# A change to a kernel

A Trainium2 kernel in raw Bass. Each change is traced through the code before it is run; then its result is given, and at the end why.

## The inputs

The reference program's inputs, by name, type and shape:

~~~text
x: float32 [100000, 128]
src: int32 [50000]
dst: int32 [50000]
edge_attr_16: float32 [50000, 16]
edge_weight: float32 [50000]
L0_gnn_lin_w: float32 [3, 128, 128]
L0_gnn_edge_w1: float32 [3, 16, 128]
L0_gnn_edge_b1: float32 [3, 128]
L0_gnn_edge_w2: float32 [3, 128, 128]
L0_gnn_edge_b2: float32 [3, 128]
L0_gnn_bias: float32 [3, 128]
L0_gnn_ln_w: float32 [3, 128]
L0_gnn_ln_b: float32 [3, 128]
L1_gnn_W: float32 [128, 128]
~~~

## The kernel

This version passes the check below. Parts that the changes do not touch are left out, as marked.

~~~python
import concourse.bass as bass
from concourse import mybir
from contextlib import ExitStack
N = 100000
E = 50000
D = 128
DE = 16
LAYERS = 3
P = 128
GT = 4
GROUPS = -(-E // (P * GT))
ITERS = GROUPS // 2
TILES = GROUPS * GT
EP = TILES * P
GE = GT * P
DUMP = N + 1
ROWS_OUT = DUMP + GE
# ... lines 18 to 29 stand in the diff
        self.credit = 2 * per if credit is None else credit
    def done(self, n, k=None):
        return n * self.per + (self.credit + (self.per if k is None else k))
    def free(self, n):
        return n * self.per + (self.credit - self.per)
def gnn(nc, t):
# ... lines 36 to 38 left out
    with ctx:
        def sb(name, shape, dt=f32):
            return ctx.enter_context(nc.sbuf_tensor(name, shape, dt))
        def ps(name):
            return ctx.enter_context(nc.psum_tensor(name, [P, GE], f32))
        def sem(name):
            return ctx.enter_context(nc.semaphore(name))
# ... lines 46 to 63 left out
        deg_b = sb("deg_b", [P, TILES])
        dis_b = sb("dis_b", [P, TILES])
# ... lines 66 to 74 left out
        src_a = sb("src_a", [P, TILES], i32)
        dst_a = sb("dst_a", [P, TILES], i32)
# ... lines 77 to 80 left out
        tmp_a = tmp_b
        src_f = sb("src_f", [P, TILES])
        cols = sb("cols", [P, TILES * 4])
        cols_out = sb("cols_out", [P, TILES * 4])
        own = sb("own", [P, 2 * TILES])
        src_row_idx = sb("src_row_idx", [P, TILES], i32)
        x1_idx = sb("x1_idx", [P, TILES], i32)
        add_idx = sb("add_idx", [P, TILES], i32)
        earlier = sb("earlier", [P, TILES])
        before = sb("before", [P, GT * GE])
# ... lines 91 to 93 left out
        first_v = sb("first_v", [TQ, GT * D])
        attr_s = sb("attr_s", [P, EP // 8])
        root_s = sb("root_s", [P, EP // 8])
        y, ho, x1, v_in, zz = (root_s[:, k * 2 * GE:(k + 1) * 2 * GE] for k in range(5))
# ... lines 98 to 104 stand in the diff
        stage_idx3 = sb("stage_idx3", [P, 2 * GT], i32)
        stage_row = sb("stage_row", [P, 2 * 2 * GT])
        stage_cols = sb("stage_cols", [P, 2 * 4 * GT])
        gat = sb("gat", [P, 2 * GE])
        rows = sb("rows", [P, 2 * GE], i32)
        rows_src = sb("rows_src", [P, 2 * GE], i32)
        attr = sb("attr", [DE + 1, 2 * GE])
# ... lines 112 to 115 left out
        xd = sb("xd", [P, 2 * GE])
# ... lines 117 to 131 left out
        def dram(name, shape, dt=f32):
            return nc.dram_tensor(name, shape, dt, kind="Internal").ap()
        node_tab = dram("node_tab", (N, 2))
        attr_d = dram("attr_d", (DE + 1, EP))
        rank3_d = dram("rank3_d", (3, EP))
# ... lines 137 to 148 stand in the diff
        seam_flat = sem("seam_flat")
        seam_down = sem("seam_down")
        edge_ready = sem("edge_ready")
        edge_stored = sem("edge_stored")
# ... lines 153 to 159 left out
        own_in = [sem("own_in0"), sem("own_in1")]
        own_kept = Count(sem("own_kept"))
        x_in = [sem("x_in0"), sem("x_in1")]
        x_based = Count(sem("x_based"))
        base_out = [sem("base_out0"), sem("base_out1")]
        dup_rows = [sem("dup_rows0"), sem("dup_rows1")]
        dup_done = Count(sem("dup_done"))
        idx_ready = sem("idx_ready")
        staged = sem("staged")
        gathered = [sem("gathered0"), sem("gathered1")]
        xd_in = [sem("xd_in0"), sem("xd_in1")]
        x1_out = [sem("x1_out0"), sem("x1_out1")]
# ... lines 172 to 175 left out
        var_ready = sem("var_ready")
        root_ready = sem("root_ready")
# ... lines 178 to 181 left out
        normed = Count(sem("normed"))
# ... lines 183 to 198 left out
        x1_ready = Count(sem("x1_ready"))
# ... lines 200 to 205 left out
        added = sem("added")
# ... lines 207 to 211 left out
        c_ready = Count(sem("c_ready"))
        def G(l, i, q):
            return i * 2 + (GROUPS * l + q)
        def cut(buf, q, b, w=P):
            return buf[:, (q * GT + b) * w:(q * GT + b + 1) * w]
        def part(buf, q, w=GE):
            return buf[:, q * w:(q + 1) * w]
        def shift(i, q, d):
            if isinstance(i, int) and not 0 <= i * 2 + q + d < GROUPS:
                return None
            return i + (q + d) // 2, (q + d) % 2
# ... lines 223 to 231 left out
        def _(sp):
# ... lines 233 to 264 left out
            for l in range(2):
                sp.dma_start(h_tab[l][0:1, :], zeros[0:1, 0:D]).then_inc(stored[l], 16)
            sp.dma_start(v_tab[0:1, :], zeros[0:1, 0:D]).then_inc(v_zeroed, 16)
            sp.wait_ge(edge_ready, 1)
            for dst, src in ((rank3_d[0], goes_on_b), (rank3_d[1], bias_row_b), (rank3_d[2], b2_row_b),
                             (attr_d[DE], root_b), (dis_d, dis_b), (head_d, head_b)):
                sp.dma_start(dst.rearrange("(p c) -> p c", c=TILES), src[:, :]).then_inc(edge_stored, 16)
            sp.wait_ge(edge_stored, 16 * 6)
            for j in range(DE):
                sp.dma_start(root_s[j * 8:(j + 1) * 8, :],
                             attr_d[DE].rearrange("(c r) -> c r", c=8)).then_inc(attr_loaded, 16)
            sp.dma_start(dis_t[:, :].rearrange("t (j p) -> t j p", j=GT),
                         dis_d.rearrange("(j t p) -> t j p", j=GT, p=P)).then_inc(turned_loaded, 16)
            with nc.allow_non_contiguous_dma(reason="one head row for each tile"):
# ... lines 279 to 307 stand in the diff
            def load_attr(l, i, q):
                sp.wait_ge(R_done.sem, R_done.free(G(l, i, q)))
                sp.dma_start(part(attr, q), attr_d[:, bass.ds(i * (-2 * GE) + (GROUPS - 1 - q) * GE, GE)]
                             ).then_inc(attr_in[q], 16)
            def load_rows(l, i, q):
                at = i * (-2 * GE) + (GROUPS - 1 - q) * GE
                n = G(l, i, q)
                sp.wait_ge(eq_ready.sem, eq_ready.free(n))
                sp.dma_start(part(rows, q), t["dst_row"][0:1, bass.ds(at, GE)]
# ... lines 317 to 332 stand in the diff
                             first_v[:, j * D:(j + 1) * D]).then_inc(firsts_out, 16)
            sp.wait_ge(firsts_out, 16 * GT)
            with sp.Fori(0, ITERS) as i:
                for q in range(2):
                    n = i * 2 + q
                    at = n * GE
                    sp.wait_ge(eqs_ready.sem, eqs_ready.free(n))
                    sp.wait_ge(M_done.sem, M_done.free(n))
                    sp.dma_start(part(rows, q), t["dst_row"][0:1, bass.ds(at, GE)]
                                 .broadcast_to([P, GE])).then_inc(v_loaded[q], 16)
                    sp.dma_start(part(rows_src, q), t["src_row"][0:1, bass.ds(at, GE)]
                                 .broadcast_to([P, GE])).then_inc(v_loaded[q], 16)
# ... lines 345 to 348 left out
        def _(pool):
            steps = [0]
            def hold(s, value):
                if isinstance(value, int):
                    pool.wait_ge(s, value)
                    return
                r = pool.to_reg(value)
                pool.wait_ge(credits_, 1)
                pool.wait_ge(s, r)
            def peeled(body):
                body(0, True)
                with pool.Fori(1, ITERS) as i:
                    body(i, False)
# ... lines 362 to 367 left out
            node_bound = pool.to_reg(N - 1)
            tab_bound = pool.to_reg(EP)
            out_bound = pool.to_reg(ROWS_OUT - 1)
# ... lines 371 to 374 left out
            def fill_node_tab(i, first):
                for q in range(2):
# ... lines 377 to 379 left out
                    pool.tensor_copy(part(stage_row, q, 2 * GT),
                                     node_row_b[:, bass.ds((i * 2 + q) * (2 * GT), 2 * GT)]).then_inc(staged, 1)
                    hold(staged, i * 2 + (q + 1))
                    for b in range(GT):
                        pool.indirect_dma_start(
                            node_tab[:, :], bass.IndirectOffsetOnAxis(ap=cut(stage_idx, q, b, 1), axis=0),
                            cut(stage_row, q, b, 2), None, bounds_check=node_bound,
                            oob_is_err=False).then_inc(tab_free[q], 16)
# ... lines 388 to 476 stand in the diff
            pool.wait_ge(v_zeroed, 16)
            for j in range(GT):
                pool.indirect_dma_start(
                    first_v[:, j * D:(j + 1) * D], None, v_tab[:, :],
# ... lines 481 to 500 stand in the diff
            v = nc.vector
            chain = [0]
            def link(ins):
                chain[0] += 1
                ins.then_inc(dve_step, 1)
                dve.wait_ge(dve_step, chain[0])
            for c in (sum_var, sum_root, row_var, row_root, own_kept, x_based, dup_done, normed, g_ready, T_done, hT_ready, R_done, rT_ready,
# ... lines 508 to 538 left out
            v.engine_nop().then_inc(var_ready, 1)
            dve.wait_ge(root_ready, 1)
            link(v.reciprocal(dis_b[:, :], root_b[:, :]))
            v.tensor_tensor(goes_on_b[:, :], tail_b[:, :], tile1, ALU.is_gt)
            v.tensor_tensor(tmp_b[:, :], head_b[:, :], tile0, ALU.max)
            link(v.tensor_tensor(b2_row_b[:, :], tail_b[:, :], tile1, ALU.min))
            link(v.scalar_tensor_tensor(b2_row_b[:, :], b2_row_b[:, :], 1.0, tmp_b[:, :], ALU.add, ALU.subtract))
            v.tensor_tensor(b2_row_b[:, :], b2_row_b[:, :], root_b[:, :], ALU.mult)
            link(v.tensor_scalar(bias_row_b[:, :], goes_on_b[:, :], -1.0, 1.0, ALU.mult, ALU.add))
# ... lines 548 to 559 stand in the diff
            v.tensor_copy(co[:, :, 3], ew_a[:, :])
            link(v.tensor_tensor(is_head_a[:, :], dst_a[:, :], dst_a_prev[:, :], ALU.not_equal))
            link(v.tensor_copy(co[:, :, 1], is_head_a[:, :]))
            v.memset(co[0:1, :, 1], 1.0)
            link(v.scalar_tensor_tensor(tmp_a[:, :], dst_a[:, :], -float(SKIP), is_head_a[:, :], ALU.add, ALU.mult))
            link(v.tensor_scalar(x1_idx[:, :], tmp_a[:, :], float(SKIP), None, ALU.add))
# ... lines 566 to 571 left out
            v.tensor_tensor(attr_s[:, :], attr_s[:, :], root_s[:, :], ALU.mult).then_inc(attr_scaled, 1)
            L2 = slice((LAYERS - 1) * D, LAYERS * D)
            link(v.bn_stats(stats[:, 0:6], last_bias[:, :]))
            link(v.bn_aggr(mv[:, 0:2], stats[:, 0:6]))
            v.engine_nop().then_inc(var_ready, 1)
            dve.wait_ge(root_ready, 2)
            link(v.reciprocal(sc[:, 0:1], sc[:, 2:3]))
# ... lines 579 to 600 stand in the diff
                    dve.wait_ge(dup_rows[q], i * 16 + 16)
                    dve.wait_ge(dup_done.sem, dup_done.done(n) - 1)
                    for b in range(GT):
                        ins = v.scalar_tensor_tensor(
                            junk[:, b * GE:(b + 1) * GE], part(rows_src, q), src_f[:, bass.ds(n * GT + b, 1)],
# ... lines 606 to 624 stand in the diff
                LW = slice(l * D, (l + 1) * D)
                K = (14, 8, 16)[l]
                turn = [None, 0, 0]
                def mark(ins):
                    if turn[0] is None:
                        chain[0] += 1
                        value = chain[0]
                    else:
                        turn[2] += 1
                        value = turn[0] * K + (chain[0] - turn[1] * K + turn[2])
# ... lines 635 to 638 left out
                def step(ins, alone=False):
                    after(mark(ins), alone)
                def settle(s, value, alone=True):
                    if alone and not isinstance(value, int):
                        value = dve.to_reg(value)
                        dve.wait_ge(credits_, 1)
                    dve.wait_ge(s, value)
# ... lines 646 to 649 left out
                def scalars(i, q, c):
                    return cols[:, bass.ds(i * (-8 * GT) + (GROUPS - 1 - q) * (4 * GT), 4 * GT)].rearrange(
                        "p (b k) -> p b k", k=4)[:, :, c]
                def col(buf, q, b, c, w):
                    at = (q * GT + b) * w + c
# ... lines 655 to 659 left out
                def row_vars(q, value):
                    after(value, alone=True)
                    r = part(rmv, q, 2 * GT).rearrange("p (b k) -> p b k", k=2)
                    for b in range(GT):
                        ins = v.bn_aggr(r[:, b, :], rstats[:, 6 * b:6 * b + 6])
                    ins.then_inc(row_var.sem, 1)
                def row_scales(q, at, done, extra):
                    r = part(rmv, q, 2 * GT).rearrange("p (b k) -> p b k", k=2)
                    s2 = part(rsc, q, 2 * GT).rearrange("p (b k) -> p b k", k=2)
# ... lines 669 to 675 stand in the diff
                    dve.wait_ge(g_ready.sem, g_ready.free(G(l, i, q)))
                    dve.wait_ge(gathered[q], i * (16 * GT) + 16 * GT)
                    return row_stats(gat, q)
                def columns(i, q):
                    return mark(v.tensor_copy(part(stage_cols, q, 4 * GT),
                                              cols[:, bass.ds(i * (-8 * GT) + (GROUPS - 1 - q) * (4 * GT), 4 * GT)]))
                def equal(i, q, bs):
                    n = G(l, i, q)
                    if bs[0] == GT - 1:
                        dve.wait_ge(rows_in[q], i * 16 + (16 * (ITERS * l + 1)))
                        dve.wait_ge(U_done.sem, U_done.free(n))
# ... lines 687 to 691 left out
                def join(i, q):
                    n = G(l, i, q)
                    dve.wait_ge(zr_ready.sem, zr_ready.done(G(l - 1, i, q)))
                    for b in reversed(range(GT)):
                        zb = z[:, b * P:(b + 1) * P]
                        ins = v.scalar_tensor_tensor(cut(z2, q, b), psH[:, b * P:(b + 1) * P],
                                                     col(stage_cols, q, b, 3, 4), zb, ALU.mult, ALU.add)
                    ins.then_inc(z_ready.sem, 1)
                def take(i, q, s):
                    b = GT - 1 - s
                    dve.wait_ge(U_done.sem, U_done.done(G(l, i, q), s + 1))
                    v.tensor_copy(carry[0:1, LW], sums(q, b, 1)).then_inc(carried.sem, 1)
                    v.bn_stats(stats[:, 6 * b:6 * b + 6], sums(q, b)).then_inc(stat_done.sem, 1)
                def sum_vars(i, q):
# ... lines 706 to 710 left out
                    dve.wait_ge(act_done.sem, act_done.free(n))
                    v.tensor_tensor(scs(q)[:, :, 0], mvs(q)[:, :, 1], scalars(i, q, 2), ALU.mult
                                    ).then_inc(sum_var.sem, 1)
                def scale1(i, q):
                    dve.wait_ge(sum_root.sem, sum_root.done(G(l, i, q)))
# ... lines 716 to 718 left out
                def scale3(i, q):
                    v.scalar_tensor_tensor(scs(q)[:, :, 1], mvs(q)[:, :, 0], -1.0, scs(q)[:, :, 0],
                                           ALU.mult, ALU.mult).then_inc(y_ready.sem, 1)
                def centred(i, q):
                    for b in range(GT):
                        ins = v.scalar_tensor_tensor(cut(y, q, b), sums(q, b), col(mv, q, b, 0, 2),
                                                     ln_w[:, LW], ALU.subtract, ALU.mult)
                    ins.then_inc(U_free.sem, 1)
                def affine(i, q):
                    dve.wait_ge(U_free.sem, U_free.done(i * 2 + q))
                    for b in range(GT):
                        ins = v.scalar_tensor_tensor(cut(y, q, b), cut(y, q, b), col(sc, q, b, 0, 2),
# ... lines 731 to 737 stand in the diff
                    this, before, nx, rows3 = (shift(i, q, d) for d in (0, -1, 1, 3))
                    rows3 = rows3 if first else None
                    if nx:
                        value = columns(*nx)
                    if before:
                        value = scale1(*before)
# ... lines 744 to 747 left out
                    if before:
                        value = scale2(*before)
# ... lines 750 to 774 left out
                    if last and before:
                        after(x_value, alone=True)
                        r_value = row_stats(x1, before[1])
                    if this:
# ... lines 779 to 785 stand in the diff
                def body(i, lo):
                    turn[:] = [i, lo, 0] if lo is not None else [None, 0, 0]
                    for q in range(2):
                        one(i, q)
                    if lo is not None:
# ... lines 791 to 796 stand in the diff
                    n = i * 2 + q
                    dve.wait_ge(m_ready.sem, m_ready.free(n))
                    v.tensor_copy(part(stage_cols, q, 4 * GT),
                                  cols_out[:, bass.ds(n * (4 * GT), 4 * GT)]).then_inc(dve_step, 1)
                    dve.wait_ge(dve_step, n + (start + 1))
                    dve.wait_ge(v_loaded[q], i * 48 + 48)
                    dve.wait_ge(C_done.sem, C_done.free(n))
# ... lines 804 to 811 left out
        def _(act):
            a = nc.scalar
            act.wait_ge(credits_, 1)
            act.wait_ge(pool_step, 1)
            act.wait_ge(var_ready, 1)
# ... lines 817 to 829 stand in the diff
            def second(buf, q, c):
                return part(buf, q, 2 * GT).rearrange("p (b k) -> p b k", k=2)[:, :, c]
            for l in range(LAYERS):
                first, last = l == 0, l == LAYERS - 1
                table = v_tab if last else h_tab[l]
                def norm_root(i, q):
                    act.wait_ge(row_var.sem, row_var.done(G(l, i, q)))
                    roots(row_root, rsc, second(rmv, q, 1), q)
                def norm(i, q):
                    act.wait_ge(normed.sem, normed.done(G(l, i, q)))
                    for b in range(GT):
                        c = (q * GT + b) * 2
# ... lines 842 to 847 stand in the diff
                        a.copy(part(hT, q), psT[:, :]).then_inc(hT_ready.sem, 1)
                    else:
                        a.activation(part(hT, q), psT[:, :], ACT.Relu, bias=ln_cols[:, LAYERS + l - 1:LAYERS + l],
                                     scale=ln_cols[:, l - 1:l]).then_inc(hT_ready.sem, 1)
                def mlp(i, q):
                    act.wait_ge(R_done.sem, R_done.done(G(l, i, q)))
                    a.activation(part(rT, q), psR[:, :], ACT.Relu).then_inc(rT_ready.sem, 1)
                def keep_z(i, q):
                    n = G(l, i, q)
                    act.wait_ge(Z_done.sem, Z_done.done(n))
                    if first:
                        act.wait_ge(U_done.sem, U_done.free(n))
                        a.copy(part(z2, q), psZ[:, :]).then_inc(z_ready.sem, 1)
                    else:
                        act.wait_ge(z_ready.sem, z_ready.done(n) - 1)
                        a.copy(z[:, :], psZ[:, :]).then_inc(zr_ready.sem, 1)
                def store(i, q):
                    act.wait_ge(act_done.sem, act_done.done(G(l, i, q)))
                    act.dma_start(
                        table[1:EP + 1, :].rearrange("(c p) d -> p c d", p=P)[
                            :, bass.ds(i * (-2 * GT) + (GROUPS - 1 - q) * GT, GT), :],
                        part(ho, q).rearrange("p (b d) -> p b d", b=GT)).then_inc(stored[q], 16)
                def sum_roots(i, q):
                    act.wait_ge(sum_var.sem, sum_var.done(G(l, i, q)))
                    roots(sum_root, sc, second(sc, q, 0), q)
                def keep_normed(i, q):
                    act.wait_ge(y_ready.sem, y_ready.done(G(l, i, q)))
                    act.wait_ge(stored[q], i * 16 + (16 + 16 * ITERS * l))
# ... lines 876 to 881 left out
                def x1_root(i, q):
                    act.wait_ge(row_var.sem, row_var.done(i * 2 + (GROUPS + q)))
                    roots(row_root, rsc, second(rmv, q, 1), q)
                def x1_norm(i, q):
                    act.wait_ge(x1_ready.sem, x1_ready.done(i * 2 + q))
                    act.wait_ge(T2_done.sem, T2_done.free(i * 2 + q))
# ... lines 888 to 892 left out
                def turned_x1(i, q):
                    act.wait_ge(T2_done.sem, T2_done.done(i * 2 + q))
                    a.copy(zT[:, :], psT[:, :]).then_inc(zT_ready.sem, 1)
                def keep_v(i, q):
                    act.wait_ge(V_done.sem, V_done.done(i * 2 + q))
                    act.wait_ge(stored[q], i * 16 + (16 + 16 * ITERS * l))
                    a.copy(part(ho, q), psR[:, :]).then_inc(act_done.sem, 1)
                    store(i, q)
                def one(i, q):
                    this, before, before2, nx, nx2, rows3 = (shift(i, q, d) for d in (0, -1, -2, 1, 2, 3))
                    rows3 = rows3 if first else None
# ... lines 904 to 922 left out
                def body(i, lo):
                    for q in range(2):
                        one(i, q)
                bodies(act, body)
            for q in range(2):
                act.wait_ge(stored[q], 16 + 16 * ITERS * LAYERS)
            with act.Fori(0, ITERS) as i:
                for q in range(2):
                    n = i * 2 + q
                    act.wait_ge(M_done.sem, M_done.done(n))
                    for b in range(GT):
                        c = (q * GT + b) * 4 + 3
                        ins = a.activation(z[:, b * P:(b + 1) * P], psZ[:, b * P:(b + 1) * P], ACT.Copy,
# ... lines 936 to 942 stand in the diff
            T = nc.tensor
            pe.wait_ge(credits_, 1)
            pe.wait_ge(loaded, 16 * 24)
# ... lines 946 to 956 left out
            pe.wait_ge(idx_ready, 1)
            for l in range(LAYERS):
                first, last = l == 0, l == LAYERS - 1
                LW = slice(l * D, (l + 1) * D)
                def turn(i, q):
# ... lines 962 to 964 left out
                    else:
                        pe.wait_ge(gathered[q], i * (16 * GT) + (16 * GT * (ITERS * l + 1)))
# ... lines 967 to 970 left out
                def mlp(i, q):
# ... lines 972 to 977 left out
                    T.matmul(psR[:, :], edge_w1[:, LW], part(attr, q), start=True, stop=True).then_inc(R_done.sem, 1)
                def per_edge(i, q, bs):
                    n = G(l, i, q)
                    if bs[0] == GT - 1:
# ... lines 982 to 984 left out
                        if not first:
                            pe.wait_ge(zr_ready.sem, zr_ready.done(G(l - 1, i, q)) - 1)
# ... lines 987 to 993 left out
                def tile_sum(i, q, s):
                    n, b = G(l, i, q), GT - 1 - s
                    if s == 0:
                        pe.wait_ge(z_ready.sem, z_ready.done(n))
                        pe.wait_ge(eq_ready.sem, eq_ready.done(n))
                        pe.wait_ge(rank3_in[q], i * 16 + (16 * (ITERS * l + 1)))
                        if last:
                            pe.wait_ge(U_free.sem, U_free.free(i * 2 + q))
                        else:
                            pe.wait_ge(act_done.sem, act_done.free(n))
# ... lines 1004 to 1006 left out
                def tile_carry(i, q, s):
                    n, b = G(l, i, q), GT - 1 - s
                    value = carried.done(n, s)
                    value = value if isinstance(value, int) else pe.to_reg(value)
                    pe.wait_ge(credits_, 1)
                    pe.wait_ge(carried.sem, value)
# ... lines 1013 to 1019 left out
                def make_v(i, q):
                    pe.wait_ge(zT_ready.sem, zT_ready.done(i * 2 + q))
                    pe.wait_ge(act_done.sem, act_done.done(G(l, i, q)) - 1)
# ... lines 1023 to 1026 left out
                def one(i, q):
                    this, before2, nx, nx2 = (shift(i, q, d) for d in (0, -2, 1, 2))
# ... lines 1029 to 1056 left out
                def body(i, lo):
                    for q in range(2):
                        one(i, q)
# ... lines 1060 to 1092 left out
    prev, after = np.concatenate([none, dst_p[:-1]]), np.concatenate([dst_p[1:], none])
# ... lines 1094 to 1096 left out
    before = (c[None, None, :] < (c.reshape(GT, P).T)[:, :, None]).astype(np.float32).reshape(P, GT * GE)
# ... lines 1098 to 1120 left out
~~~

## The check

Each version is built for the chip and then run in the instruction-level simulator with its race detector on. The run must end, and the outputs must be finite and agree with the reference within bounds. A version can fail by a data race, a semaphore race, a deadlock, NaN or inf, wrong values, a read of memory that it has not written, or a refusal by the build. The simulator fills memory that was never written with NaN and refuses most reads of bytes that still belong to an earlier tile.

## Change 1, to the kernel above

~~~diff
--- before.py
+++ after.py
@@ -18,12 +18,12 @@
 SKIP = 2 * N
 LN_EPS = 1e-5
 FAR = 2.0 * EP
-RP, CR = 780, 13
-CHUNKS = RP // CR
-REST = N - P * RP
+XP, CHUNKS = 125, GROUPS + 2
+CR = N // (XP * CHUNKS)
+assert XP * CHUNKS * CR == N
 CW = CR * D
 TQ = TILES // GT
-STAGED_BEFORE = GROUPS * (2 + LAYERS + 1) + 1
+STAGED_BEFORE = GROUPS * (2 + LAYERS) + 1
 class Count:
     def __init__(self, sem, per=1, credit=None):
         self.sem, self.per = sem, per
@@ -98,7 +98,8 @@
         zT = root_s[:, 10 * GE:11 * GE]
         xin = sb("xin", [P, 2 * CW])
         xout = sb("xout", [P, 2 * CW])
-        hT, rT, z2 = (xin[:, k * 2 * GE:(k + 1) * 2 * GE] for k in range(3))
+        hT, rT = (xin[:, k * 2 * GE:(k + 1) * 2 * GE] for k in range(2))
+        z2 = sb("z2", [P, 2 * GE])
         base = sb("base", [P, D])
         stage_idx = sb("stage_idx", [P, 2 * GT], i32)
         stage_idx2 = sb("stage_idx2", [P, 2 * GT], i32)
@@ -137,12 +138,16 @@
         dis_d = dram("dis_d", (EP,))
         head_d = dram("head_d", (EP,))
         h_tab = [dram(f"h_tab{l}", (EP + 1, D)) for l in range(2)]
+        x_dst = dram("x_dst", [EP, D])
         v_tab = dram("v_tab", (EP + 1, D))
         out = t["out"]
         credits_ = sem("credits_")
         loaded = sem("loaded")
         zeroed = sem("zeroed")
         v_zeroed = sem("v_zeroed")
+        srcs_ready = sem("srcs_ready")
+        xd_stored = [sem("xd_stored0"), sem("xd_stored1")]
+        xd_loaded = [sem("xd_loaded0"), sem("xd_loaded1")]
         dve_step = sem("dve_step")
         pool_step = sem("pool_step")
         seam_up = sem("seam_up")
@@ -279,29 +284,29 @@
                 for j in range(GT):
                     sp.dma_start(first_head[:, j:j + 1],
                                  head_d.rearrange("(j t p) -> j t p", j=GT, p=P)[j, :, 0:1]).then_inc(turned_loaded, 16)
-            xv = t["x"][0:P * RP, :].rearrange("(p r) d -> p (r d)", p=P)
-            ov = out[0:P * RP, :].rearrange("(p r) d -> p (r d)", p=P)
-            with sp.Fori(0, CHUNKS // 2) as i:
+            xv = t["x"].rearrange("(p r) d -> p (r d)", p=XP)
+            ov = out[0:N, :].rearrange("(p r) d -> p (r d)", p=XP)
+            def load_x(c, q):
+                sp.dma_start(part(xin, q, CW)[0:XP, :], xv[:, bass.ds(c * CW, CW)]).then_inc(x_in[q], 16)
+            def store_based(c, q):
+                sp.dma_start(ov[:, bass.ds(c * CW, CW)], part(xout, q, CW)[0:XP, :]).then_inc(base_out[q], 16)
+            for q in range(2):
+                load_x(q, q)
+            with sp.Fori(0, ITERS) as i:
                 for q in range(2):
-                    sp.wait_ge(x_based.sem, x_based.free(i * 2 + q))
-                    sp.dma_start(part(xin, q, CW), xv[:, bass.ds((i * 2 + q) * CW, CW)]).then_inc(x_in[q], 16)
-                for q in range(2):
-                    sp.wait_ge(x_based.sem, x_based.done(i * 2 + q))
-                    sp.dma_start(ov[:, bass.ds((i * 2 + q) * CW, CW)], part(xout, q, CW)).then_inc(base_out[q], 16)
-            sp.wait_ge(x_based.sem, x_based.free(CHUNKS))
-            rest_in = xin[0:REST // 5, 0:5 * D]
-            sp.dma_start(rest_in, t["x"][P * RP:N, :].rearrange("(p r) d -> p (r d)", r=5)).then_inc(x_in[0], 16)
-            sp.wait_ge(x_based.sem, x_based.done(CHUNKS))
-            sp.dma_start(out[P * RP:N, :].rearrange("(p r) d -> p (r d)", r=5),
-                         xout[0:REST // 5, 0:5 * D]).then_inc(edge_stored, 16)
+                    n = i * 2 + q
+                    sp.wait_ge(x_based.sem, x_based.done(n))
+                    load_x(n + 2, q)
+                    store_based(n, q)
+                    sp.wait_ge(dup_done.sem, dup_done.free(n))
+                    sp.dma_start(part(rows_src, q), t["src_row"][0:1, bass.ds(n * GE, GE)]
+                                 .broadcast_to([P, GE])).then_inc(dup_rows[q], 16)
+            for q in range(2):
+                sp.wait_ge(x_based.sem, x_based.done(CHUNKS - 2 + q))
+                store_based(CHUNKS - 2 + q, q)
             sp.dma_start(out[DUMP:ROWS_OUT, :].rearrange("(p r) d -> p (r d)", p=P),
                          zeros[:, 0:GT * D]).then_inc(edge_stored, 16)
             sp.dma_start(out[N:N + 1, :], zeros[0:1, 0:D]).then_inc(edge_stored, 16)
-            with sp.Fori(0, ITERS) as i:
-                for q in range(2):
-                    sp.wait_ge(dup_done.sem, dup_done.free(i * 2 + q))
-                    sp.dma_start(part(rows_src, q), t["src_row"][0:1, bass.ds((i * 2 + q) * GE, GE)]
-                                 .broadcast_to([P, GE])).then_inc(dup_rows[q], 16)
             sp.wait_ge(attr_scaled, 1)
             sp.dma_start(attr_d[0:DE].rearrange("j (c r) -> (j c) r", c=8), attr_s[:, :]).then_inc(attr_stored, 16)
             sp.wait_ge(attr_stored, 16)
@@ -317,16 +322,40 @@
                              .broadcast_to([P, GE])).then_inc(rows_in[q], 16)
                 sp.wait_ge(U_done.sem, U_done.free(n))
                 sp.dma_start(part(rank3, q), rank3_d[:, bass.ds(at, GE)]).then_inc(rank3_in[q], 16)
+            def x_dst_rows(i, q):
+                return x_dst.rearrange("(c p) d -> p c d", p=P)[
+                    :, bass.ds(i * (-2 * GT) + (GROUPS - 1 - q) * GT, GT), :]
+            def move_x_dst(l, i, q):
+                xd_set = part(xd, q).rearrange("p (b d) -> p b d", b=GT)
+                if l == LAYERS - 2:
+                    sp.wait_ge(xd_in[q], i * (16 * GT) + 16 * GT)
+                    sp.dma_start(x_dst_rows(i, q), xd_set).then_inc(xd_stored[q], 16)
+                if l == LAYERS - 1:
+                    sp.wait_ge(x1_ready.sem, x1_ready.free(i * 2 + q))
+                    sp.dma_start(xd_set, x_dst_rows(i, q)).then_inc(xd_loaded[q], 16)
             for l in range(LAYERS):
+                if l == LAYERS - 1:
+                    for q in range(2):
+                        sp.wait_ge(xd_stored[q], 16 * ITERS)
                 load_attr(l, 0, 0)
-                with sp.Fori(0, ITERS - 1) as i:
+                load_attr(l, 0, 1)
+                load_rows(l, 0, 0)
+                load_attr(l, 1, 0)
+                load_rows(l, 0, 1)
+                move_x_dst(l, 0, 0)
+                with sp.Fori(1, ITERS - 1) as i:
                     load_attr(l, i, 1)
                     load_rows(l, i, 0)
+                    move_x_dst(l, i - 1, 1)
                     load_attr(l, i + 1, 0)
                     load_rows(l, i, 1)
+                    move_x_dst(l, i, 0)
                 load_attr(l, ITERS - 1, 1)
                 load_rows(l, ITERS - 1, 0)
+                move_x_dst(l, ITERS - 2, 1)
                 load_rows(l, ITERS - 1, 1)
+                move_x_dst(l, ITERS - 1, 0)
+                move_x_dst(l, ITERS - 1, 1)
             sp.wait_ge(firsts_in, 16 * GT)
             for j in range(GT):
                 sp.dma_start(v_tab[1:EP + 1, :].rearrange("(j t p) d -> j t p d", j=GT, p=P)[j, :, 0, :],
@@ -388,89 +417,89 @@
             peeled(fill_node_tab)
             for q in range(2):
                 pool.wait_ge(tab_free[q], 16 * GT * ITERS)
-            with pool.Fori(0, ITERS) as i:
-                for q in range(2):
-                    hold(own_kept.sem, own_kept.free(i * 2 + q))
-                    pool.tensor_copy(part(stage_idx, q, GT),
-                                     src_a[:, bass.ds((i * 2 + q) * GT, GT)]).then_inc(staged, 1)
-                    hold(staged, i * 2 + (2 * ITERS + q + 1))
-                    for b in range(GT):
-                        pool.indirect_dma_start(
-                            cut(stage_row, q, b, 2), None, node_tab[:, :],
-                            bass.IndirectOffsetOnAxis(ap=cut(stage_idx, q, b, 1), axis=0),
-                            bounds_check=node_bound, oob_is_err=False).then_inc(own_in[q], 16)
-            pool.wait_ge(own_kept.sem, own_kept.done(GROUPS - 1))
-            pool.wait_ge(idx_ready, 1)
-            steps[0] = 4 * ITERS
+            pool.tensor_copy(part(stage_idx2, 0, GT), src_a[:, (GROUPS - 1) * GT:GROUPS * GT]).then_inc(staged, 1)
+            hold(staged, 2 * ITERS + 1)
+            steps[0] = 2 * ITERS + 1
+            def fetch_own(q):
+                for b in range(GT):
+                    pool.indirect_dma_start(
+                        cut(stage_row, q, b, 2), None, node_tab[:, :],
+                        bass.IndirectOffsetOnAxis(ap=cut(stage_idx2, q, b, 1), axis=0),
+                        bounds_check=node_bound, oob_is_err=False).then_inc(own_in[q], 16)
+            fetch_own(0)
             for l in range(LAYERS):
                 last = l == LAYERS - 1
                 if l:
+                    pool.wait_ge(srcs_ready, 1)
                     for q in range(2):
                         pool.wait_ge(stored[q], 16 + 16 * ITERS * l)
                 if last:
                     for q in range(2):
                         pool.wait_ge(base_out[q], 16 * (CHUNKS // 2))
-                    pool.wait_ge(edge_stored, 16 * 9)
+                    pool.wait_ge(edge_stored, 16 * 8)
                 idx = src_a if l == 0 else src_row_idx
                 table, bound = (t["x"], node_bound) if l == 0 else (h_tab[l - 1], tab_bound)
+                def at(i, q):
+                    return bass.ds(i * (-2 * GT) + (GROUPS - 1 - q) * GT, GT)
                 def fetch(i, q, value):
-                    at = i * (-2 * GT) + (GROUPS - 1 - q) * GT
                     hold(T_done.sem, T_done.free(G(l, i, q)))
-                    pool.tensor_copy(part(stage_idx, q, GT), idx[:, bass.ds(at, GT)]).then_inc(staged, 1)
+                    nx = shift(i, q, 1)
+                    if l == 0 and nx:
+                        hold(own_kept.sem, own_kept.free(nx[0] * 2 + nx[1]))
+                        pool.tensor_copy(part(stage_idx2, nx[1], GT), src_a[:, at(*nx)])
+                    if l == LAYERS - 2:
+                        if shift(i, q, -2):
+                            hold(xd_stored[q], i * 16)
+                        pool.tensor_copy(part(stage_idx2, q, GT), dst_a[:, at(i, q)])
+                    pool.tensor_copy(part(stage_idx, q, GT), idx[:, at(i, q)]).then_inc(staged, 1)
                     hold(staged, value)
                     for b in reversed(range(GT)):
                         pool.indirect_dma_start(
                             cut(gat, q, b), None, table[:, :],
                             bass.IndirectOffsetOnAxis(ap=cut(stage_idx, q, b, 1), axis=0),
                             bounds_check=bound, oob_is_err=False).then_inc(gathered[q], 16)
-                def stage_sent(i, q):
-                    return pool.tensor_copy(part(stage_idx3, q, GT),
-                                            x1_idx[:, bass.ds(i * (-2 * GT) + (GROUPS - 1 - q) * GT, GT)])
-                def fetch_x(i, q, value):
-                    at = i * (-2 * GT) + (GROUPS - 1 - q) * GT
-                    if shift(i, q, -2):
-                        hold(x1_out[q], i * (16 * GT))
-                    sent = shift(i, q, -1)
-                    if sent:
-                        stage_sent(*sent)
-                    pool.tensor_copy(part(stage_idx2, q, GT), dst_a[:, bass.ds(at, GT)]).then_inc(staged, 1)
+                    if l == 0 and nx:
+                        fetch_own(nx[1])
+                    if l == LAYERS - 2:
+                        for b in range(GT):
+                            pool.indirect_dma_start(
+                                cut(xd, q, b), None, t["x"][:, :],
+                                bass.IndirectOffsetOnAxis(ap=cut(stage_idx2, q, b, 1), axis=0),
+                                bounds_check=node_bound, oob_is_err=False).then_inc(xd_in[q], 16)
+                def send_x1(i, q, value):
+                    hold(x1_ready.sem, x1_ready.done(i * 2 + q))
+                    pool.tensor_copy(part(stage_idx3, q, GT), x1_idx[:, at(i, q)]).then_inc(staged, 1)
                     hold(staged, value)
-                    for b in range(GT):
-                        pool.indirect_dma_start(
-                            cut(xd, q, b), None, t["x"][:, :],
-                            bass.IndirectOffsetOnAxis(ap=cut(stage_idx2, q, b, 1), axis=0),
-                            bounds_check=node_bound, oob_is_err=False).then_inc(xd_in[q], 16)
-                    if sent:
-                        send_x1(*sent)
-                def send_x1(i, q):
-                    hold(x1_ready.sem, x1_ready.done(i * 2 + q))
                     for b in range(GT):
                         pool.indirect_dma_start(
                             out[:, :], bass.IndirectOffsetOnAxis(ap=cut(stage_idx3, q, b, 1), axis=0),
                             cut(x1, q, b), None, bounds_check=node_bound,
                             oob_is_err=False).then_inc(x1_out[q], 16)
                 if not last:
-                    with pool.Fori(0, ITERS) as i:
+                    for q in range(2):
+                        fetch(0, q, steps[0] + q + 1)
+                    with pool.Fori(1, ITERS - 1) as i:
                         for q in range(2):
                             fetch(i, q, i * 2 + (steps[0] + q + 1))
-                    steps[0] += 2 * ITERS
+                    for q in range(2):
+                        fetch(ITERS - 1, q, steps[0] + GROUPS - 1 + q)
+                    steps[0] += GROUPS
                     continue
-                def body(i, value):
-                    for q in range(2):
-                        fetch(i, q, value + (2 * q + 1))
-                        fetch_x(i - 2, q, value + (2 * q + 2))
-                for n in range(4):
+                for n in range(5):
                     fetch(n // 2, n % 2, steps[0] + n + 1)
-                body(2, steps[0] + 4)
+                fetch(2, 1, steps[0] + 6)
+                send_x1(0, 0, steps[0] + 7)
+                steps[0] += 7
                 with pool.Fori(3, ITERS) as i:
-                    body(i, i * 4 + (steps[0] - 4))
-                steps[0] += 4 * ITERS - 4
-                for n in range(4):
-                    fetch_x(ITERS - 2 + n // 2, n % 2, steps[0] + n + 1)
-                steps[0] += 5
-                stage_sent(ITERS - 1, 1).then_inc(staged, 1)
-                hold(staged, steps[0])
-                send_x1(ITERS - 1, 1)
+                    value = i * 4 + (steps[0] - 12)
+                    fetch(i, 0, value + 1)
+                    send_x1(i - 3, 1, value + 2)
+                    fetch(i, 1, value + 3)
+                    send_x1(i - 2, 0, value + 4)
+                steps[0] += 4 * (ITERS - 3)
+                for n in range(GROUPS - 5, GROUPS):
+                    steps[0] += 1
+                    send_x1(n // 2, n % 2, steps[0])
             for q in range(2):
                 pool.wait_ge(stored[q], 16 + 16 * ITERS * LAYERS)
                 pool.wait_ge(x1_out[q], 16 * GT * ITERS)
@@ -481,20 +510,29 @@
                     bass.IndirectOffsetOnAxis(ap=first_idx[:, j:j + 1], axis=0),
                     bounds_check=tab_bound, oob_is_err=False).then_inc(firsts_in, 16)
             assert steps[0] == STAGED_BEFORE, steps[0]
-            def add_messages(i, first):
+            def stage_add(n, q):
+                pool.tensor_copy(part(stage_idx, q, GT), add_idx[:, bass.ds(n * GT, GT)]).then_inc(staged, 1)
+            def add_message(i, q, next_too=True):
+                n = i * 2 + q
+                hold(c_ready.sem, c_ready.done(n))
+                hold(staged, n + (STAGED_BEFORE + 1))
+                if not isinstance(n, int) or n:
+                    hold(added, n * (16 * GT))
+                for b in range(GT):
+                    pool.indirect_dma_start(
+                        out[:, :], bass.IndirectOffsetOnAxis(ap=cut(stage_idx, q, b, 1), axis=0),
+                        cut(ho, q, b), None, bounds_check=out_bound,
+                        oob_is_err=True, compute_op=ALU.add).then_inc(added, 16)
+                if next_too:
+                    stage_add(n + 1, 1 - q)
+            stage_add(0, 0)
+            for q in range(2):
+                add_message(0, q)
+            with pool.Fori(1, ITERS - 1) as i:
                 for q in range(2):
-                    n = i * 2 + q
-                    hold(c_ready.sem, c_ready.done(n))
-                    if q or not first:
-                        hold(added, n * (16 * GT))
-                    pool.tensor_copy(part(stage_idx, 0, GT), add_idx[:, bass.ds(n * GT, GT)]).then_inc(staged, 1)
-                    hold(staged, n + (steps[0] + 1))
-                    for b in range(GT):
-                        pool.indirect_dma_start(
-                            out[:, :], bass.IndirectOffsetOnAxis(ap=cut(stage_idx, 0, b, 1), axis=0),
-                            cut(ho, q, b), None, bounds_check=out_bound,
-                            oob_is_err=True, compute_op=ALU.add).then_inc(added, 16)
-            peeled(add_messages)
+                    add_message(i, q)
+            add_message(ITERS - 1, 0)
+            add_message(ITERS - 1, 1, False)
             pool.wait_ge(added, 16 * GT * GROUPS)
         @block.vector
         def _(dve):
@@ -548,12 +586,13 @@
             v.tensor_tensor(bias_row_b[:, :], bias_row_b[:, :], root_b[:, :], ALU.mult)
             row2 = node_row_b[:, :].rearrange("p (c k) -> p c k", k=2)
             v.tensor_copy(row2[:, :, 0], pos1)
-            v.tensor_copy(row2[:, :, 1], deg_b[:, :])
+            v.tensor_copy(row2[:, :, 1], dis_b[:, :])
             link(v.scalar_tensor_tensor(tmp_b[:, :], dst_b[:, :], -float(SKIP), is_head_b[:, :], ALU.add, ALU.mult))
             v.tensor_scalar(node_idx_b[:, :], tmp_b[:, :], float(SKIP), None, ALU.add).then_inc(edge_ready, 1)
             cc = cols[:, :].rearrange("p (c k) -> p c k", k=4)
             co = cols_out[:, :].rearrange("p (c k) -> p c k", k=4)
             v.tensor_copy(cc[:, :, 0], dst_a[:, :])
+            v.memset(cc[:, :, 3], 0.0)
             v.tensor_copy(co[:, :, 0], dst_a[:, :])
             v.tensor_copy(co[:, :, 2], src_a[:, :])
             v.tensor_copy(src_f[:, :], src_a[:, :])
@@ -579,22 +618,13 @@
             link(v.scalar_tensor_tensor(base[:, :], last_bias[:, :], mv[:, 0:1], ln_w[:, L2], ALU.subtract, ALU.mult))
             link(v.scalar_tensor_tensor(base[:, :], base[:, :], sc[:, 0:1], ln_b[:, L2], ALU.mult, ALU.add))
             link(v.tensor_scalar(base[:, :], base[:, :], 0.0, None, ALU.max))
-            def add_base(q, parts, n):
-                xi = xin[0:parts, q * CW:q * CW + n * D].rearrange("p (r d) -> p r d", d=D)
-                xo = xout[0:parts, q * CW:q * CW + n * D].rearrange("p (r d) -> p r d", d=D)
-                bb = base[0:parts, :].rearrange("p (o d) -> p o d", o=1).broadcast_to([parts, n, D])
-                return v.tensor_tensor(xo, xi, bb, ALU.add)
+            def add_base(q):
+                xi, xo = (part(buf, q, CW)[0:XP, :].rearrange("p (r d) -> p r d", d=D) for buf in (xin, xout))
+                bb = base[0:XP, :].rearrange("p (o d) -> p o d", o=1).broadcast_to([XP, CR, D])
+                v.tensor_tensor(xo, xi, bb, ALU.add).then_inc(x_based.sem, 1)
             for q in range(2):
                 dve.wait_ge(x_in[q], 16)
-                add_base(q, P, CR).then_inc(x_based.sem, 1)
-            with dve.Fori(1, CHUNKS // 2) as i:
-                for q in range(2):
-                    dve.wait_ge(x_in[q], i * 16 + 16)
-                    dve.wait_ge(base_out[q], i * 16)
-                    add_base(q, P, CR).then_inc(x_based.sem, 1)
-            dve.wait_ge(x_in[0], 16 * (CHUNKS // 2 + 1))
-            dve.wait_ge(base_out[0], 16 * (CHUNKS // 2))
-            add_base(0, REST // 5, 5).then_inc(x_based.sem, 1)
+                add_base(q)
             with dve.Fori(0, ITERS) as i:
                 for q in range(2):
                     n = i * 2 + q
@@ -606,19 +636,14 @@
                             before[:, b * GE:(b + 1) * GE], ALU.is_equal, ALU.mult,
                             accum_out=earlier[:, bass.ds(n * GT + b, 1)])
                     ins.then_inc(dup_done.sem, 1)
+                    dve.wait_ge(x_in[q], i * 16 + 32)
+                    dve.wait_ge(base_out[q], i * 16 + 16)
+                    add_base(q)
             dve.wait_ge(dup_done.sem, dup_done.done(GROUPS - 1))
             v.tensor_tensor(tmp_a[:, :], src_f[:, :], dump_a[:, :], ALU.subtract)
             link(v.tensor_scalar(earlier[:, :], earlier[:, :], 0.0, None, ALU.is_equal))
             link(v.tensor_tensor(tmp_a[:, :], tmp_a[:, :], earlier[:, :], ALU.mult))
             link(v.tensor_tensor(add_idx[:, :], tmp_a[:, :], dump_a[:, :], ALU.add))
-            dve.wait_ge(own_kept.sem, own_kept.done(GROUPS - 1))
-            ow = own[:, :].rearrange("p (c k) -> p c k", k=2)
-            v.tensor_copy(src_row_idx[:, :], ow[:, :, 0])
-            v.tensor_scalar(earlier[:, :], ow[:, :, 1], 0.0, None, ALU.is_gt)
-            v.tensor_scalar(tmp_a[:, :], ow[:, :, 1], 1e-30, None, ALU.max).then_inc(var_ready, 1)
-            dve.wait_ge(root_ready, 3)
-            link(v.reciprocal(tmp_a[:, :], tmp_a[:, :]))
-            link(v.tensor_tensor(cc[:, :, 3], tmp_a[:, :], earlier[:, :], ALU.mult))
             v.engine_nop().then_inc(idx_ready, 1)
             for l in range(LAYERS):
                 first, last = l == 0, l == LAYERS - 1
@@ -669,7 +694,9 @@
                     dve.wait_ge(row_root.sem, row_root.done(at))
                     step(v.reciprocal(s2[:, :, 0], s2[:, :, 0]))
                     if extra is not None:
-                        step(v.tensor_tensor(s2[:, :, 0], s2[:, :, 0], extra, ALU.mult))
+                        dve.wait_ge(own_in[q], extra)
+                        own_dis = part(stage_row, q, 2 * GT).rearrange("p (b k) -> p b k", k=2)[:, :, 1]
+                        step(v.tensor_tensor(s2[:, :, 0], s2[:, :, 0], own_dis, ALU.mult))
                     v.scalar_tensor_tensor(s2[:, :, 1], r[:, :, 0], -1.0, s2[:, :, 0],
                                            ALU.mult, ALU.mult).then_inc(done.sem, 1)
                 def norm_stats(i, q):
@@ -731,7 +758,9 @@
                                                      ln_b[:, LW], ALU.mult, ALU.add)
                     return mark(ins)
                 def make_x1(i, q):
-                    dve.wait_ge(xd_in[q], i * (16 * GT) + 16 * GT)
+                    dve.wait_ge(xd_loaded[q], i * 16 + 16)
+                    if shift(i, q, -2):
+                        dve.wait_ge(x1_out[q], i * (16 * GT))
                     dve.wait_ge(zz_ready.sem, zz_ready.free(i * 2 + q))
                     return mark(v.scalar_tensor_tensor(part(x1, q), part(y, q), 0.0, part(xd, q), ALU.max, ALU.add))
                 def one(i, q):
@@ -779,7 +808,7 @@
                         sum_vars(*this)
                     if rows3:
                         row_vars(rows3[1], r_value)
-                        row_scales(rows3[1], G(l, *rows3), normed, scalars(*rows3, 3))
+                        row_scales(rows3[1], G(l, *rows3), normed, rows3[0] * (16 * GT) + 16 * GT)
                     if last and before:
                         row_vars(before[1], r_value)
                         row_scales(before[1], before[0] * 2 + (GROUPS + before[1]), x1_ready, None)
@@ -791,6 +820,12 @@
                         assert turn[2] == K, (l, turn[2])
                         chain[0] += K * (ITERS - 3)
                 bodies(dve, body)
+                if first:
+                    dve.wait_ge(own_kept.sem, own_kept.done(GROUPS - 1))
+                    ow = own[:, :].rearrange("p (c k) -> p c k", k=2)
+                    link(v.tensor_copy(src_row_idx[:, :], ow[:, :, 0]))
+                    link(v.tensor_copy(cc[:, :, 3], ow[:, :, 1]))
+                    v.engine_nop().then_inc(srcs_ready, 1)
             start = chain[0]
             with dve.Fori(0, ITERS) as i:
                 for q in range(2):
@@ -817,13 +852,6 @@
             a.activation(root_b[:, :], deg_b[:, :], ACT.Sqrt).then_inc(root_ready, 1)
             act.wait_ge(var_ready, 2)
             a.activation(sc[:, 2:3], mv[:, 1:2], ACT.Sqrt, bias=eps[:, :]).then_inc(root_ready, 1)
-            with act.Fori(0, ITERS) as i:
-                for q in range(2):
-                    act.wait_ge(own_in[q], i * (16 * GT) + 16 * GT)
-                    a.copy(own[:, bass.ds((i * 2 + q) * (2 * GT), 2 * GT)],
-                           part(stage_row, q, 2 * GT)).then_inc(own_kept.sem, 1)
-            act.wait_ge(var_ready, 3)
-            a.activation(tmp_a[:, :], tmp_a[:, :], ACT.Sqrt).then_inc(root_ready, 1)
             def roots(done, to, var, q):
                 s = part(to, q, 2 * GT).rearrange("p (b k) -> p b k", k=2)[:, :, 0]
                 a.activation(s, var, ACT.Sqrt, bias=eps[:, :]).then_inc(done.sem, 1)
@@ -842,6 +870,9 @@
                         ins = a.activation(cut(gat, q, b), cut(gat, q, b), ACT.Relu,
                                            bias=rsc[:, c + 1:c + 2], scale=rsc[:, c:c + 1])
                     ins.then_inc(g_ready.sem, 1)
+                    act.wait_ge(own_in[q], i * (16 * GT) + 16 * GT)
+                    a.copy(own[:, bass.ds(i * (-4 * GT) + (GROUPS - 1 - q) * (2 * GT), 2 * GT)],
+                           part(stage_row, q, 2 * GT)).then_inc(own_kept.sem, 1)
                 def turned(i, q):
                     act.wait_ge(T_done.sem, T_done.done(G(l, i, q)))
                     if first:
@@ -936,7 +967,7 @@
                                            scale=stage_cols[:, c:c + 1])
                     ins.then_inc(m_ready.sem, 1)
                     act.wait_ge(C_done.sem, C_done.done(n))
-                    act.wait_ge(staged, n + STAGED_BEFORE)
+                    act.wait_ge(staged, n + (STAGED_BEFORE + 1))
                     a.copy(part(ho, q), psT[:, :]).then_inc(c_ready.sem, 1)
         @block.tensor
         def _(pe):
~~~

### Trace

1. The hunks, in order.
 - Constants: `XP, CHUNKS = 125, GROUPS + 2`, `CR`, and `STAGED_BEFORE` loses one `GROUPS`.
 - Buffers: `xin`/`xout` change width, and `z2` becomes its own tensor. `x_dst` (DRAM) and five semaphores are new.
 - SP: base loads and stores merge with the `dup_rows` loop. `move_x_dst` is added and the edge loads are reordered.
 - Pool: own rows are fetched inside layer 0, `xd` inside layer 1, and `send_x1` stands alone. Messages are staged one ahead.
 - DVE: column 1 of `row2` becomes `dis_b`, `cc[:,:,3]` gets a memset, and `add_base` moves into the dup loop. `row_scales` reads `stage_row`, `make_x1` waits differently, and `srcs_ready` is added.
 - ACT: the own copy moves into `norm`, one root goes, and the `staged` wait rises by one.

2. Sizes. GROUPS = 98, ITERS = 49, CHUNKS = 100 and CR = 100000/12500 = 8, so the assert holds and CW = 1024. `xin` has 2048 columns, and `hT` and `rT` take 1024 each, an exact fit. `xin` and `xout` each shrink by 5120 bytes and `z2` adds 4096, so the SBUF total falls. `xv` has 800 rows per partition, and chunk 99 ends at column 102400, the row's end.

3. Base loop. Can `load_x(n + 2, q)` overwrite unread data? SP first waits `x_based.done(n)`, which is n+3 with a credit of 2, so chunk n has been read. DVE waits `x_in[q]` at `i * 16 + 32`: 32 at i=0 (second load), 800 at i=48 (fiftieth). Before rewriting `xout` it waits `base_out[q]` at `i * 16 + 16`, the store of chunk n. Each semaphore has one DMA in flight, as the Trainium skill advises when it warns against a shared count. SP at n=2 needs `add_base` of chunk 2, which follows dup trip 0, whose rows SP has already issued, so there is no cycle. `base_out` ends at 800 = 16*50. `edge_stored` gets 6+2 = 8, matching the new wait. All loads land before `idx_ready`, so `hT`/`rT` cannot meet a late load.

4. `staged` count. The fill gives 98 and the first own copy 99. Layers 0 and 1 add 196, making 295. In the last layer the five fetches take 296 to 300, `fetch(2, 1)` 301 and `send_x1(0, 0)` 302. The loop value at i=3 is 12+302-12 = 302, so its four values run 303 to 306. After 46 trips the count is 486, and five sends end at 491 = 98*5+1. The assert holds. Sends in the loop run from group 1 to group 92, and the tail covers 93 to 97.

5. Own rows. Does `fetch_own(nx[1])` overwrite a `stage_row` slot still in use? Pool holds `own_kept.free(n)`, equal to `done(n-2)`. ACT raises `own_kept` after its copy, and that follows `normed.done`. DVE raises `normed` only after the multiply with `own_dis`. Both readers are therefore finished, and the old index list has been consumed because `own_in` was met. Group 97 goes first, into slot 0, matching `(GROUPS - 1 - q)`. `own_in` reaches i*64+64 for both waits. The last fetch has `nx` None.

6. Does that hold create a cycle? `fetch(m)` now needs `norm(m-1)`. DVE and ACT handle one `rows3` group per step in order, and `norm(m-1)` needs only gather m-1 and own row m-1, both issued by `fetch(m-1)` or earlier. Group 1 needs only the credit; group 2's own row needs `norm(0)`. No cycle follows.

7. The unsignalled Pool copy into `stage_idx2` precedes the copy that raises `staged`. Each Q7 core takes its next instruction after its own share, as the Trainium skill states, so completion on all cores covers the earlier copy too.

8. Scale values. `own_dis` replaces the reciprocal root computed from the gathered degree; `dis_b` is the reciprocal of `root_b`, itself the square root of `deg_b`. Zero rows for nodes without incoming edges still give scale 0 if the omitted clear stands. The printed lines do not show `deg_b` on padding. `stage_cols` column 3 is zero in layer 0, where `join` is not used; DVE writes the real values before layer 1. The multiply still costs one step, so K = 14 is unchanged.

9. Removed waits. Pool no longer waits `idx_ready`, but layer 0 needs only `src_a`. `src_row_idx` is protected by `srcs_ready`, raised after `own_kept.done(97)` = 100 and linked copies. `x1_idx` and `add_idx` are read later, behind the same `srcs_ready` wait. The third `var_ready` and `root_ready` vanish on both engines together.

10. `xd` in layer 1. Pool waits `xd_stored[q]` at i*16 before refilling; SP waits `xd_in[q]` at i*64+64 before storing. SP reaches the store of n-2 after `load_attr(n)`, needing R_done(n-2), and `load_rows(n-1)`, needing eq and U of n-3. PE's `one` names only groups up to `nx2`, so those steps do not need gather n. The calls cover (0,0), then (i-1,1) and (i,0) for i=1..47, then (47,1), (48,0), (48,1): each once.

11. `xd` in layer 2. SP first waits both `xd_stored` at 784, ordering DRAM and the buffer. Each reload waits `x1_ready.free(n)`, so DVE has read n-2. DVE waits `xd_loaded` at i*16+16. Could `x1` be overwritten while being sent? `make_x1` waits `x1_out[q]` at i*64, covering n-2. That also protects `stage_idx3`, since `send_x1(n)` follows `x1_ready.done(n)`.

12. Last-layer order. `make_x1(n)` needs send n-2, issued after fetch n+3, which needs T_done(n+1). PE's turn is at most two groups ahead, so group n+1 is turned at about step n-1, while DVE makes x1(n) at step n+1. Progress continues.

13. Messages. The stage for message 0 makes `staged` 492, and `add_message(n)` waits n+492. The copy for n+1 goes to slot 1-q after `added` reached n*64, so DMA n-1 has released that slot. ACT's n+492 means message n was staged after adds up to n-2 finished, so its `ho` slot is free. Staging n does not need `c_ready` of n, so no loop forms; message 97 is staged by `add_message(48, 0)`.

14. The riskiest new access is `fetch_own` into `stage_row`, with readers on DVE and ACT; `hold(own_kept.sem, own_kept.free(...))` closes it through `normed`. The remaining doubt is hidden step order and padding. The forecast is a pass.

Verdict before the run: it passes the check (chance of passing: 79 in 100).

### Result

The version passed the check.

## Why change 1 passed

A near version read memory that it had not written, or went out of bounds:

~~~text
RuntimeError: Attempt to read data for sbuf tensor cols (id: 41) accessed memory that's partially uninitialized
~~~

From that version to this one:

~~~diff
--- before.py
+++ after.py
@@ -593,4 +593,5 @@
             co = cols_out[:, :].rearrange("p (c k) -> p c k", k=4)
             v.tensor_copy(cc[:, :, 0], dst_a[:, :])
+            v.memset(cc[:, :, 3], 0.0)
             v.tensor_copy(co[:, :, 0], dst_a[:, :])
             v.tensor_copy(co[:, :, 2], src_a[:, :])
~~~

The easiest place to break was `cols`, column 3. Before the change, `link(v.tensor_tensor(cc[:, :, 3], tmp_a[:, :], earlier[:, :], ALU.mult))` filled it before the layer loop. The change removes that line. It writes the real values only after layer 0's bodies, with `link(v.tensor_copy(cc[:, :, 3], ow[:, :, 1]))`.

During layer 0, `if nx:` still runs `columns(*nx)`. That call copies `4 * GT` = 16 consecutive columns of `cols` into `stage_cols`, so it reads all four columns of each of four tiles. `v.memset(cc[:, :, 3], 0.0)` has already written column 3, so the copy reads zeros. `join`, which uses column 3 through `col(stage_cols, q, b, 3, 4)`, is not used in layer 0, which fills `z2` by ACT's copy instead. The zeros are therefore not used, and the true values stand before layer 1.

The near version lacks only this memset. Its message, "sbuf tensor cols" "partially uninitialized", fits that: the printed lines write column 0 and, without the memset, leave column 3 unwritten until layer 0 is over; the writes of columns 1 and 2 are not printed. The message names no instruction; the reader is likely the copy in `columns`. The deciding rule is the check's: a version can fail by a read of memory that it has not written, whether or not the value is used later. What the near version would do on a chip is not run.

The trace in hindsight. The forecast was right. Step 8 decided the real risk: "`stage_cols` column 3 is zero in layer 0", with the true values written before layer 1. It did not quote the memset or say that the copy would otherwise read unwritten bytes, and step 14 ranked `fetch_own` as the riskiest access instead.

Step 1 is false where it says "the edge loads are reordered": the first trip is peeled out of the loop, and `load_attr` and `load_rows` run in the same order as before, with only `move_x_dst` put between them. No later step rests on that.

Steps 6, 10 and 12 rest partly on left-out schedules: the order inside DVE's, ACT's and PE's `one`. Step 10's inference from `nx2` is a guess, because at step n-2 `nx2` is group n itself. Step 8 leaves the clear of `node_tab` and padding degrees open. The pass settles these doubts for the simulated run only.

To carry over. When a change moves the fill of one column of a packed buffer to a later phase, check every earlier copy that takes the whole packed row: it reads that column even if nothing uses the value yet.
